# A change to a kernel

A Trainium2 kernel in Tile for eight cores. Each change is traced through the code before it is run; then its result is given, and at the end why.

## The inputs

From the reference program:

~~~python
kernel_name = 'mk_cond_seq_d2_seqx_r2_06de17'
~~~

The reference program's inputs, by name, type and shape, before any split over the cores:

~~~text
x: bfloat16 [8, 512, 512]
cond_2048: bfloat16 [8, 1024]
mask_BxSx1_fk1: bfloat16 [8, 512, 1]
L0_cond_ln_w: bfloat16 [512]
L0_cond_ln_b: bfloat16 [512]
L0_cond_Wq: bfloat16 [512, 512]
L0_cond_bq: bfloat16 [512]
L0_cond_Wk: bfloat16 [512, 512]
L0_cond_bk: bfloat16 [512]
L0_cond_Wv: bfloat16 [512, 512]
L0_cond_bv: bfloat16 [512]
L0_cond_W_emb: bfloat16 [1024, 1024]
L0_cond_b_emb: bfloat16 [1024]
L0_cond_ln2_w: bfloat16 [512]
L0_cond_ln2_b: bfloat16 [512]
L0_cond_W_out: bfloat16 [512, 512]
L0_cond_b_out: bfloat16 [512]
L1_cond_ln_g: bfloat16 [512]
L1_cond_ln_b: bfloat16 [512]
L1_cond_ada_w: bfloat16 [1536, 1024]
L1_cond_ada_b: bfloat16 [1536]
L1_cond_in_proj_w: bfloat16 [2048, 512]
L1_cond_conv_w: bfloat16 [1024, 4]
L1_cond_conv_b: bfloat16 [1024]
L1_cond_x_proj_w: bfloat16 [96, 1024]
L1_cond_dt_proj_w: bfloat16 [1024, 64]
L1_cond_dt_proj_b: bfloat16 [1024]
L1_cond_A_log: bfloat16 [1024, 16]
L1_cond_D_param: bfloat16 [1024]
L1_cond_out_proj_w: bfloat16 [512, 1024]
~~~

## The kernel

This version passes the check below.

~~~python
import concourse.bass as bass
import concourse.tile as tile
from concourse import mybir
from concourse.masks import make_identity
BF = mybir.dt.bfloat16
F32 = mybir.dt.float32
AF = mybir.ActivationFunctionType
ALU = mybir.AluOpType
AX = mybir.AxisListType
ET = mybir.EngineType
CORES = ("core_a", "core_b", "hbm")
EPS = 1e-5
N = 16
HALF = 256
NSPLIT = 3
REP = 48
NDA = 6
SET_EXP = "natural_log_exp_and_others"
def input_shard_spec():
    return {
        "x": (CORES, None, None),
        "cond_2048": (CORES, None),
        "mask_BxSx1_fk1": (CORES, None, None),
    }
def kernel(tc: tile.TileContext, ins: dict, outs: list) -> None:
    nc = tc.nc
    engines = {ET.Activation, ET.PE, ET.DVE, ET.Pool, ET.SP}
    with (
        tc.sbuf_pool(name="keep", bufs=1) as keep,
        tc.tile_pool(name="dr", bufs=1, space=bass.MemoryType.DRAM) as dr,
        tc.psum_pool(name="ps0", bufs=1) as ps0,
    ):
        with tc.sbuf_pool(name="early", bufs=1) as early, tc.psum_pool(name="ps", bufs=8) as ps:
            with tc.manual_schedule(engines=engines):
                env = front(tc, nc, ins, keep, early, ps, ps0, dr)
        with (
            tc.sbuf_pool(name="late", bufs=1, reuse_waits="tile") as late,
            tc.psum_pool(name="ps2", bufs=1, reuse_waits="tile") as ps2,
        ):
            with tc.manual_schedule(engines=engines):
                back(tc, nc, outs[0], keep, late, ps2, ps0, dr, env)
class Env:
    pass
def front(tc, nc, ins, keep, early, ps, ps0, dr):
    V, S, G, PE, SY = nc.vector, nc.scalar, nc.gpsimd, nc.tensor, nc.sync
    def mm_tile(shape, dt=F32, name="mm"):
        return ps.tile(shape, dt, name=name, tag="mm", bufs=7)
    x_sb = early.tile([128, 4, 512], BF, name="x_sb")
    x_ap = ins["x"].rearrange("b (i p) d -> p (b i) d", p=128)
    for i in range(4):
        (SY if i % 2 == 0 else S).dma_start(out=x_sb[:, i, :], in_=x_ap[:, i, :])
    rows_a = early.tile([16, 128], BF, name="rows_a")
    def vec_rows(eng, dst, nm):
        eng.dma_start(out=dst, in_=ins[nm].rearrange("(r f) -> r f", f=128))
    def row(nm, name, eng, lo=0, hi=512):
        t = early.tile([1, hi - lo], BF, name=name)
        eng.dma_start(out=t[:], in_=ins[nm][lo:hi].rearrange("(o f) -> o f", o=1))
        return t
    def load_w(nm, eng, kt, f):
        t = early.tile([128, kt, f], BF, name="w_" + nm)
        eng.dma_start(out=t[:], in_=ins[nm].rearrange("(k p) f -> p k f", p=128))
        return t
    vec_rows(SY, rows_a[0:4, :], "L0_cond_ln_w")
    vec_rows(S, rows_a[4:8, :], "L0_cond_ln_b")
    S.preload_act_table_set(SET_EXP)
    SY.dma_start(out=rows_a[8:16, :], in_=ins["cond_2048"].rearrange("b (r f) -> (b r) f", f=128))
    wk = load_w("L0_cond_Wk", SY, 4, 512)
    kv_rows = early.tile([2, 512], BF, name="kv_rows")
    kb_rows = early.tile([2, 512], BF, name="kb_rows")
    warm = early.tile([128, 512], BF, name="warm")
    V.memset(warm[:], 0.0)
    V.memset(kv_rows[:], 1.0)
    V.memset(kb_rows[:], 1.0)
    mrow = early.tile([1, 512], BF, name="mrow")
    mcol_bf = early.tile([128, 4], BF, name="mcol_bf")
    G.dma_start(out=mrow[:], in_=ins["mask_BxSx1_fk1"].rearrange("b t o -> (b o) t"))
    G.dma_start(out=kb_rows[1:2, :], in_=ins["L0_cond_bk"].rearrange("(o f) -> o f", o=1))
    G.dma_start(out=mcol_bf[:], in_=ins["mask_BxSx1_fk1"].rearrange("b (i p) o -> p (b i o)", p=128))
    wv = load_w("L0_cond_Wv", SY, 4, 512)
    bvB = early.tile([128, 512], BF, name="bvB")
    SY.dma_start(out=bvB[:], in_=ins["L0_cond_bv"][0:512].partition_broadcast(128))
    wq = load_w("L0_cond_Wq", SY, 4, 512)
    convw = early.tile([128, 8, 4], BF, name="convw")
    SY.dma_start(out=convw[:], in_=ins["L1_cond_conv_w"].rearrange("(e p) j -> p e j", p=128))
    bq_row = row("L0_cond_bq", "bq_row", SY)
    row_specs = [("L0_cond_b_emb", 8), ("L0_cond_ln2_w", 4), ("L0_cond_ln2_b", 4), ("L1_cond_ln_g", 4),
                 ("L1_cond_ln_b", 4), ("L1_cond_ada_b", 12), ("L1_cond_conv_b", 8), ("L1_cond_D_param", 8)]
    nb = sum(r for _, r in row_specs)
    rows_b = early.tile([nb, 128], BF, name="rows_b")
    off_b, o = {}, 0
    for nm, r in row_specs:
        off_b[nm] = (o, o + r)
        o += r
    for nm, _ in row_specs:
        vec_rows(SY, rows_b[off_b[nm][0]:off_b[nm][1], :], nm)
    wemb = load_w("L0_cond_W_emb", SY, 8, 1024)
    bo_row = row("L0_cond_b_out", "bo_row", SY)
    wout0 = load_w("L0_cond_W_out", SY, 4, 512)
    alog = early.tile([128, 8, N], BF, name="alog")
    SY.dma_start(out=alog[:], in_=ins["L1_cond_A_log"].rearrange("(e p) n -> p e n", p=128))
    dtw_n = early.tile([128, 8, 64], BF, name="dtw_n")
    SY.dma_start(out=dtw_n[:], in_=ins["L1_cond_dt_proj_w"].rearrange("(e p) r -> p e r", p=128))
    dtwT = keep.tile([97, 1024], BF, name="dtwT")
    V.memset(dtwT[64:96, :], 0.0)
    SY.dma_start(out=dtwT[96:97, :], in_=ins["L1_cond_dt_proj_b"].rearrange("(o f) -> o f", o=1))
    gate_row = early.tile([1, 512], BF, name="gate_row")
    SY.dma_start(out=gate_row[:], in_=ins["L1_cond_ada_b"][1024:1536].rearrange("(o f) -> o f", o=1))
    adaT = early.tile([128, 8, 1024], BF, name="adaT")
    adaG = early.tile([128, 8, 512], BF, name="adaG")
    SY.dma_start_transpose(out=adaT[:], in_=ins["L1_cond_ada_w"][0:1024, :])
    SY.dma_start_transpose(out=adaG[:], in_=ins["L1_cond_ada_w"][1024:1536, :])
    winT = keep.tile([128, 4, 2048], BF, name="winT")
    SY.dma_start_transpose(out=winT[:, :, 0:1024], in_=ins["L1_cond_in_proj_w"][0:1024, :])
    xpT = keep.tile([128, 8, 96], BF, name="xpT")
    SY.dma_start_transpose(out=xpT[:], in_=ins["L1_cond_x_proj_w"][:, :])
    SY.dma_start_transpose(out=winT[:, :, 1024:2048], in_=ins["L1_cond_in_proj_w"][1024:2048, :])
    ident = keep.tile([128, 128], BF, name="ident")
    make_identity(nc, ident[:])
    nhalf = keep.tile([128, 4], F32, name="nhalf")
    V.memset(nhalf[:], -0.5)
    eps_c = keep.tile([128, 1], F32, name="eps_c")
    V.memset(eps_c[:], EPS)
    ones_row = early.tile([1, 128], BF, name="ones_row")
    V.memset(ones_row[:], 1.0)
    ind2 = early.tile([128, 2], BF, name="ind2")
    V.memset(ind2[:], 0.0)
    V.memset(ind2[0:64, 0:1], 1.0)
    V.memset(ind2[64:128, 1:2], 1.0)
    att_bd = early.tile([128, 4, 128], BF, name="att_bd")
    G.memset(att_bd[:], 0.0)
    mcol = early.tile([128, 4], F32, name="mcol")
    G.tensor_copy(out=mcol[:], in_=mcol_bf[:])
    G.tensor_scalar(out=kv_rows[0:1, :], in0=mrow[:], scalar1=-1.0, scalar2=1.0e6, op0=ALU.add, op1=ALU.mult)
    xin = keep.tile([128, 8, 515], BF, name="xin")
    G.memset(xin[:, :, 0:3], 0.0)
    xd = keep.tile([97, 512], BF, name="xd")
    G.memset(xd[96:97, :], 1.0)
    pw = ps0.tile([128, 512], F32, name="pw", tag="acc", bufs=1)
    def fill(n):
        for _ in range(n):
            PE.matmul(pw[:], lhsT=warm[:, 0:128], rhs=warm[:], start=True, stop=True)
    fill(10)
    def stats(src, name):
        st = early.tile([128, 6], F32, name=name + "_st", tag="st", bufs=4)
        V.bn_stats(out=st[:], in_=src)
        mv = early.tile([128, 2], F32, name=name + "_mv", tag="mv", bufs=8)
        V.bn_aggr(out=mv[:], in_=st[:])
        return mv
    def rstd_act(mv, name):
        r = early.tile([128, 1], F32, name=name + "_r", tag="rstd", bufs=8)
        S.activation(out=r[:], in_=mv[:, 1:2], func=AF.Ln, bias=eps_c[:])
        S.activation(out=r[:], in_=r[:], func=AF.Exp, scale=-0.5)
        return r
    def rstd_pool(mv, name):
        r = early.tile([128, 1], F32, name=name + "_r", tag="rstd", bufs=8)
        V.tensor_scalar_add(out=mv[:, 1:2], in0=mv[:, 1:2], scalar1=EPS)
        G.tensor_tensor(out=r[:], in0=mv[:, 1:2], in1=nhalf[:, 0:1], op=ALU.pow)
        return r
    def hat(dst, src, mv, r):
        V.tensor_scalar(out=dst, in0=src, scalar1=mv[:, 0:1], scalar2=r[:], op0=ALU.subtract, op1=ALU.mult)
    xhat = early.tile([128, 4, 512], BF, name="xhat", tag="t2")
    xnT = early.tile([128, 4, 512], BF, name="xnT")
    pend = []
    for i in range(4):
        mv = stats(x_sb[:, i, :], f"ln1_{i}")
        pend.append((mv, rstd_act(mv, f"ln1_{i}")))
        if i >= 1:
            hat(xhat[:, i - 1, :], x_sb[:, i - 1, :], *pend[i - 1])
    hat(xhat[:, 3, :], x_sb[:, 3, :], *pend[3])
    pa = mm_tile([128, 16], BF, name="pa")
    PE.transpose(out=pa[:], in_=rows_a[:], identity=ident[0:16, 0:16])
    cols_a = keep.tile([128, 16], F32, name="cols_a")
    S.copy(out=cols_a[:], in_=pa[:])
    pts = [mm_tile([128, 512], BF, name="pt") for k in range(4)]
    for i in range(4):
        for k in range(4):
            PE.transpose(out=pts[k][:, i * 128:(i + 1) * 128], in_=xhat[:, i, k * 128:(k + 1) * 128], identity=ident[:])
        fill(3 if i < 3 else 4)
    for k in range(4):
        if k % 2 == 0:
            S.activation(out=xnT[:, k, :], in_=pts[k][:], func=AF.Identity, scale=cols_a[:, k:k + 1], bias=cols_a[:, 4 + k:5 + k])
        else:
            V.tensor_scalar(out=xnT[:, k, :], in0=pts[k][:], scalar1=cols_a[:, k:k + 1], scalar2=cols_a[:, 4 + k:5 + k],
                            op0=ALU.mult, op1=ALU.add)
    cnd = cols_a[:, 8:16]
    sg = keep.tile([128, 8], F32, name="sg")
    S.activation(out=sg[:], in_=cnd, func=AF.Exp, scale=-1.0)
    V.tensor_scalar_add(out=sg[:], in0=sg[:], scalar1=1.0)
    V.reciprocal(out=sg[:], in_=sg[:])
    sc_bf = keep.tile([128, 8], BF, name="sc_bf")
    V.tensor_tensor(out=sc_bf[:], in0=cnd, in1=sg[:], op=ALU.mult)
    dw = keep.tile([128, 8, 4, 128], BF, name="dw")
    dD = keep.tile([128, 8, 128], BF, name="dD")
    def conv_diag(e):
        G.tensor_tensor(out=dw[:, e], in0=ident[:].unsqueeze(1).to_broadcast([128, 4, 128]),
                        in1=convw[:, e, :].unsqueeze(2).to_broadcast([128, 4, 128]), op=ALU.mult)
    ek = early.tile([128, 4, 512], BF, name="ek", tag="t1")
    ksum = keep.tile([128, 4], F32, name="ksum")
    for j in range(4):
        pk = mm_tile([128, 512], name="pk")
        for k in range(4):
            PE.matmul(pk[:], lhsT=wk[:, k, j * 128:(j + 1) * 128], rhs=xnT[:, k, :], start=(k == 0), stop=False)
        PE.matmul(pk[:], lhsT=kb_rows[:, j * 128:(j + 1) * 128], rhs=kv_rows[:], start=False, stop=True)
        nm = early.tile([128, 1], F32, name="nm", tag="nm", bufs=4)
        V.tensor_reduce(out=nm[:], in_=pk[:], axis=AX.X, op=ALU.max, negate=True)
        S.activation(out=ek[:, j, :], in_=pk[:], func=AF.Exp, bias=nm[:], accum_out=ksum[:, j:j + 1])
    sc_rep = early.tile([128, 8, 128], BF, name="sc_rep")
    v_sb = early.tile([128, 4, 512], BF, name="v_sb")
    def values(i):
        pv = mm_tile([128, 512], name="pv")
        for k in range(4):
            PE.matmul(pv[:], lhsT=xnT[:, k, i * 128:(i + 1) * 128], rhs=wv[:, k, :], start=(k == 0), stop=(k == 3))
        V.tensor_tensor(out=v_sb[:, i, :], in0=pv[:], in1=bvB[:], op=ALU.add)
    ekT = early.tile([128, 4, 512], BF, name="ekT")
    def keys_t(i):
        pt = mm_tile([128, 512], BF, name="pt")
        for j in range(4):
            PE.transpose(out=pt[:, j * 128:(j + 1) * 128], in_=ek[:, j, i * 128:(i + 1) * 128], identity=ident[:])
        S.activation(out=ekT[:, i, :], in_=pt[:], func=AF.Copy, scale=mcol[:, i:i + 1])
    eq = early.tile([128, 4, 512], BF, name="eq", tag="t3")
    eqT = early.tile([128, 4, 512], BF, name="eqT")
    def queries(i):
        pq = mm_tile([128, 512], name="pq")
        for k in range(4):
            PE.matmul(pq[:], lhsT=xnT[:, k, i * 128:(i + 1) * 128], rhs=wq[:, k, :], start=(k == 0), stop=False)
        PE.matmul(pq[:], lhsT=ones_row[:], rhs=bq_row[:], start=False, stop=True)
        qm = early.tile([128, 8], F32, name="qm", tag="qm", bufs=2)
        pq3 = pq[:].rearrange("p (h d) -> p h d", d=64)
        V.tensor_reduce(out=qm[:], in_=pq3, axis=AX.X, op=ALU.max)
        qs = early.tile([128, 8, 64], F32, name="qs", tag="f32tmp", bufs=4)
        V.tensor_tensor(out=qs[:], in0=pq3, in1=qm[:].unsqueeze(2).to_broadcast([128, 8, 64]), op=ALU.subtract)
        S.activation(out=eq[:, i, :], in_=qs[:].rearrange("p h d -> p (h d)"), func=AF.Exp)
    rqs = {}
    def query_sums(hf):
        p = mm_tile([128, 2, 8], name="pqs")
        for q in range(2):
            i = 2 * hf + q
            for j in range(4):
                PE.matmul(p[:, q, 2 * j:2 * j + 2], lhsT=eqT[:, j, i * 128:(i + 1) * 128], rhs=ind2[:], start=True, stop=True)
        rq = early.tile([128, 2, 8], F32, name="rq", tag="rq", bufs=2)
        V.reciprocal(out=rq[:], in_=p[:])
        rqs[hf] = rq
    def queries_t(i):
        pt = mm_tile([128, 512], BF, name="pt")
        for j in range(4):
            PE.transpose(out=pt[:, j * 128:(j + 1) * 128], in_=eq[:, i, j * 128:(j + 1) * 128], identity=ident[:])
        S.copy(out=eqT[:, :, i * 128:(i + 1) * 128], in_=pt[:].rearrange("p (j t) -> p j t", j=4))
    for e in range(6):
        conv_diag(e)
    G.tensor_copy(out=sc_rep[:], in_=sc_bf[:].unsqueeze(2).to_broadcast([128, 8, 128]))
    for e in range(6, 8):
        conv_diag(e)
    values(0)
    queries(0)
    for i in range(4):
        keys_t(i)
    values(1)
    queries(1)
    values(2)
    queries_t(0)
    queries(2)
    values(3)
    queries_t(1)
    queries(3)
    queries_t(2)
    rk = keep.tile([128, 4], F32, name="rk")
    V.reciprocal(out=rk[:], in_=ksum[:])
    patt = mm_tile([128, 4, 128], name="patt")
    for j in range(4):
        for i in range(4):
            PE.matmul(patt[:, j, :], lhsT=ekT[:, i, j * 128:(j + 1) * 128], rhs=v_sb[:, i, j * 128:(j + 1) * 128],
                      start=(i == 0), stop=(i == 3))
    for lo in (0, 64):
        V.tensor_tensor(out=att_bd[lo:lo + 64, :, lo:lo + 64], in0=patt[lo:lo + 64, :, lo:lo + 64],
                        in1=rk[lo:lo + 64, :].unsqueeze(2).to_broadcast([64, 4, 64]), op=ALU.mult)
    queries_t(3)
    query_sums(0)
    pb = mm_tile([128, nb], BF, name="pb")
    PE.transpose(out=pb[:], in_=rows_b[:], identity=ident[0:nb, 0:nb])
    cols_b = keep.tile([128, nb], F32, name="cols_b")
    S.copy(out=cols_b[:], in_=pb[:])
    def colb(nm, a=0, b=None):
        lo, hi = off_b[nm]
        return cols_b[:, lo + a:(hi if b is None else lo + b)]
    def g_add1(ap):
        G.tensor_scalar(out=ap, in0=ap, scalar1=1.0, scalar2=1.0, op0=ALU.add, op1=ALU.mult)
    def cond_product(w, name):
        p = mm_tile([128, 8, REP], name=name)
        for m in range(8):
            for k in range(8):
                PE.matmul(p[:, m, :], lhsT=w[:, k, m * 128:(m + 1) * 128], rhs=sc_rep[:, k, 0:REP],
                          start=(k == 0), stop=(k == 7))
        return p[:, :, 0]
    pe_ = cond_product(wemb, "pe_")
    emb = keep.tile([128, 8], F32, name="emb")
    s2 = keep.tile([128, 4], F32, name="s2")
    b2 = keep.tile([128, 4], F32, name="b2")
    V.tensor_tensor(out=emb[:], in0=pe_, in1=colb("L0_cond_b_emb"), op=ALU.add)
    g_add1(emb[:, 0:4])
    G.tensor_tensor(out=s2[:], in0=emb[:, 0:4], in1=colb("L0_cond_ln2_w"), op=ALU.mult)
    G.tensor_tensor(out=b2[:], in0=emb[:, 0:4], in1=colb("L0_cond_ln2_b"), op=ALU.mult)
    G.tensor_tensor(out=b2[:], in0=b2[:], in1=emb[:, 4:8], op=ALU.add)
    yhat = early.tile([128, 4, 512], BF, name="yhat", tag="t2")
    yns = {}
    def attend(i, rstd):
        py = mm_tile([128, 512], name="py")
        for j in range(4):
            PE.matmul(py[:, j * 128:(j + 1) * 128], lhsT=eqT[:, j, i * 128:(i + 1) * 128], rhs=att_bd[:, j, :],
                      start=True, stop=True)
        y = early.tile([128, 512], BF, name="y", tag="y", bufs=2)
        V.tensor_tensor(out=y[:].rearrange("p (h d) -> p h d", d=64), in0=py[:].rearrange("p (h d) -> p h d", d=64),
                        in1=rqs[i // 2][:, i % 2, :].unsqueeze(2).to_broadcast([128, 8, 64]), op=ALU.mult)
        mv = stats(y[:], f"ln2_{i}")
        yns[i] = (y[:], mv, rstd(mv, f"ln2_{i}"))
    Aneg = keep.tile([128, 8, N], F32, name="Aneg")
    S.activation(out=Aneg[:], in_=alog[:], func=AF.Exp)
    attend(0, rstd_act)
    attend(1, rstd_act)
    query_sums(1)
    S.preload_act_table_set("silu_and_others")
    hat(yhat[:, 0, :], *yns[0])
    hat(yhat[:, 1, :], *yns[1])
    pad = cond_product(adaT, "pad")
    x1 = keep.tile([128, 4, 512], F32, name="x1")
    x1h = early.tile([128, 4, 512], BF, name="x1h", tag="t1")
    hT = early.tile([128, 4, 512], BF, name="hT", tag="t3")
    xn3T = keep.tile([128, 4, 512], BF, name="xn3T")
    pos, x1s = {}, {}
    def resid_start(i):
        pos[i] = mm_tile([128, 512], name="po")
        PE.matmul(pos[i][:], lhsT=ident[:], rhs=x_sb[:, i, :], start=True, stop=False)
        PE.matmul(pos[i][:], lhsT=ones_row[:], rhs=bo_row[:], start=False, stop=False)
    def hidden(hf):
        pt = mm_tile([128, 4, HALF], BF, name="pt")
        for k in range(4):
            for q in range(2):
                i = 2 * hf + q
                PE.transpose(out=pt[:, k, q * 128:(q + 1) * 128], in_=yhat[:, i, k * 128:(k + 1) * 128], identity=ident[:])
        for k in range(4):
            S.activation(out=hT[:, k, hf * HALF:(hf + 1) * HALF], in_=pt[:, k, :], func=AF.Silu,
                         scale=s2[:, k:k + 1], bias=b2[:, k:k + 1])
    def resid(i, now=True):
        po = pos[i]
        for k in range(4):
            PE.matmul(po[:], lhsT=hT[:, k, i * 128:(i + 1) * 128], rhs=wout0[:, k, :], start=False, stop=(k == 3))
        if now:
            resid_stats(i)
    def resid_stats(i):
        po = pos[i]
        mv = stats(po[:], f"ln3_{i}")
        x1s[i] = (mv, rstd_pool(mv, f"ln3_{i}"))
    def x1hat(i, eng):
        mv, r = x1s[i]
        if eng is V:
            hat(x1h[:, i, :], pos[i][:], mv, r)
        else:
            nmr = early.tile([128, 1], F32, name="nmr", tag="nmr", bufs=2)
            G.tensor_scalar(out=nmr[:], in0=mv[:, 0:1], scalar1=r[:], scalar2=-1.0, op0=ALU.mult, op1=ALU.mult)
            S.activation(out=x1h[:, i, :], in_=pos[i][:], func=AF.Identity, scale=r[:], bias=nmr[:])
    def keep_x1(i):
        S.copy(out=x1[:, i, :], in_=pos[i][:])
    s3 = keep.tile([128, 4], F32, name="s3")
    b3 = keep.tile([128, 4], F32, name="b3")
    def modulate(hf):
        pt = [mm_tile([128, 2, HALF], BF, name="pt") for _ in range(2)]
        for k in range(4):
            for q in range(2):
                i = 2 * hf + q
                PE.transpose(out=pt[k % 2][:, k // 2, q * 128:(q + 1) * 128], in_=x1h[:, i, k * 128:(k + 1) * 128], identity=ident[:])
        return pt
    def modulate_evac(hf, pt, both):
        tsl = slice(hf * HALF, (hf + 1) * HALF)
        for k in range(4):
            if both and k % 2 == 0:
                S.activation(out=xn3T[:, k, tsl], in_=pt[k % 2][:, k // 2, :], func=AF.Identity, scale=s3[:, k:k + 1], bias=b3[:, k:k + 1])
            else:
                V.tensor_scalar(out=xn3T[:, k, tsl], in0=pt[k % 2][:, k // 2, :], scalar1=s3[:, k:k + 1], scalar2=b3[:, k:k + 1],
                                op0=ALU.mult, op1=ALU.add)
    gate = keep.tile([128, 512], BF, name="gate")
    def make_gate():
        pg = ps0.tile([128, 512], F32, name="pg", tag="acc", bufs=1)
        for k in range(8):
            PE.matmul(pg[:], lhsT=sc_rep[:, k, :], rhs=adaG[:, k, :], start=(k == 0), stop=False)
        PE.matmul(pg[:], lhsT=ones_row[:], rhs=gate_row[:], start=False, stop=True)
        return lambda: S.copy(out=gate[:], in_=pg[:])
    hidden(0)
    G.tensor_tensor(out=dD[:], in0=ident[:].unsqueeze(1).to_broadcast([128, 8, 128]),
                    in1=colb("L1_cond_D_param").unsqueeze(2).to_broadcast([128, 8, 128]), op=ALU.mult)
    attend(2, rstd_pool)
    attend(3, rstd_pool)
    resid_start(0)
    resid_start(1)
    hat(yhat[:, 2, :], *yns[2])
    hat(yhat[:, 3, :], *yns[3])
    ada = keep.tile([128, 8], F32, name="ada")
    V.tensor_tensor(out=ada[:], in0=pad, in1=colb("L1_cond_ada_b", 0, 8), op=ALU.add)
    g_add1(ada[:, 4:8])
    G.tensor_tensor(out=s3[:], in0=ada[:, 4:8], in1=colb("L1_cond_ln_g"), op=ALU.mult)
    G.tensor_tensor(out=b3[:], in0=ada[:, 4:8], in1=colb("L1_cond_ln_b"), op=ALU.mult)
    G.tensor_tensor(out=b3[:], in0=b3[:], in1=ada[:, 0:4], op=ALU.add)
    resid(0)
    resid(1)
    hidden(1)
    resid_start(2)
    resid_start(3)
    pdw = mm_tile([64, 1024], BF, name="pdw")
    for e in range(8):
        PE.transpose(out=pdw[:, e * 128:(e + 1) * 128], in_=dtw_n[:, e, :], identity=ident[:])
    x1hat(0, V)
    x1hat(1, V)
    S.copy(out=dtwT[0:64, :], in_=pdw[:])
    pm = modulate(0)
    modulate_evac(0, pm, True)
    resid(2)
    resid(3, False)
    u = keep.tile([128, 8, 512], BF, name="u")
    sz = keep.tile([128, 8, 512], BF, name="sz")
    B_t = keep.tile([128, 4, N], BF, name="B_t")
    def in_proj(alloc, e2, hf, eng):
        t0 = hf * HALF
        pi = alloc([128, 2, HALF], name="pi")
        for q in range(2):
            e = 2 * e2 + q
            for k in range(4):
                PE.matmul(pi[:, q, :], lhsT=winT[:, k, e * 128:(e + 1) * 128], rhs=xn3T[:, k, t0:t0 + HALF],
                          start=(k == 0), stop=(k == 3))
        dst = xin[:, 2 * e2:2 * e2 + 2, 3 + t0:3 + t0 + HALF]
        if eng is V:
            return [("V", lambda: V.tensor_copy(out=dst, in_=pi[:]))]
        return [("S", lambda: S.copy(out=dst, in_=pi[:]))]
    def conv(alloc, e2, hf, func):
        t0 = hf * HALF
        pc = alloc([128, 2, HALF], name="pc")
        for q in range(2):
            e = 2 * e2 + q
            for j in range(4):
                PE.matmul(pc[:, q, :], lhsT=dw[:, e, j, :], rhs=xin[:, e, t0 + j:t0 + j + HALF],
                          start=(j == 0), stop=(j == 3))
        return [("S", lambda e=2 * e2 + q, q=q: S.activation(
            out=u[:, e, t0:t0 + HALF], in_=pc[:, q, :], func=func, bias=colb("L1_cond_conv_b", e, e + 1))) for q in range(2)]
    def z_proj(alloc, e2, hf, func):
        t0 = hf * HALF
        pz = alloc([128, 2, HALF], name="pz")
        for q in range(2):
            e = 2 * e2 + q
            for k in range(4):
                PE.matmul(pz[:, q, :], lhsT=winT[:, k, 1024 + e * 128:1024 + (e + 1) * 128], rhs=xn3T[:, k, t0:t0 + HALF],
                          start=(k == 0), stop=(k == 3))
        return [("S", lambda: S.activation(out=sz[:, 2 * e2:2 * e2 + 2, t0:t0 + HALF], in_=pz[:], func=func))]
    def x_proj(alloc, hf):
        t0 = hf * HALF
        px = alloc([96, HALF], name="px")
        for e in range(8):
            PE.matmul(px[:], lhsT=xpT[:, e, :], rhs=u[:, e, t0:t0 + HALF], start=(e == 0), stop=(e == 7))
        return [("V", lambda: V.tensor_copy(out=xd[0:96, t0:t0 + HALF], in_=px[:]))]
    def b_cols(alloc, hf):
        pB = alloc([128, 2, 32], BF, name="pB")
        for q in range(2):
            tb = 2 * hf + q
            PE.transpose(out=pB[:, q, :], in_=xd[64:96, tb * 128:(tb + 1) * 128], identity=ident[64:96, 64:96])
        return [("V", lambda: V.tensor_copy(out=B_t[:, 2 * hf:2 * hf + 2, :], in_=pB[:, :, 0:16]))]
    def run(fs):
        for _, f in fs:
            f()
    run(in_proj(mm_tile, 0, 0, V))
    run(in_proj(mm_tile, 1, 0, S))
    resid_stats(3)
    x1hat(2, V)
    x1hat(3, S)
    G.tensor_scalar(out=Aneg[:], in0=Aneg[:], scalar1=-1.0, scalar2=1.0, op0=ALU.mult, op1=ALU.mult)
    run(conv(mm_tile, 0, 0, AF.Silu))
    keep_x1(0)
    run(in_proj(mm_tile, 2, 0, V))
    run(conv(mm_tile, 1, 0, AF.Silu))
    keep_x1(1)
    run(in_proj(mm_tile, 3, 0, V))
    run(conv(mm_tile, 2, 0, AF.Silu))
    run(conv(mm_tile, 3, 0, AF.Silu))
    keep_x1(2)
    keep_x1(3)
    run(z_proj(mm_tile, 0, 0, AF.Silu))
    run(x_proj(mm_tile, 0))
    dt_sb = keep.tile([128, 8, 512], F32, name="dt_sb")
    def dt_proj(alloc, e2, hf):
        t0 = hf * HALF
        pd = alloc([128, 2, HALF], name="pd")
        for q in range(2):
            e = 2 * e2 + q
            PE.matmul(pd[:, q, :], lhsT=dtwT[:, e * 128:(e + 1) * 128], rhs=xd[:, t0:t0 + HALF], start=True, stop=True)
        return [("S", lambda: S.activation(out=dt_sb[:, 2 * e2:2 * e2 + 2, t0:t0 + HALF], in_=pd[:], func=AF.Softplus))]
    env = Env()
    env.__dict__.update({k: v for k, v in locals().items() if k != "env"})
    env.cscr = [dr.tile([N, HALF], BF, name=f"cscr{hf}") for hf in range(2)]
    SY.dma_start(out=env.cscr[0][:], in_=xd[80:96, 0:HALF])
    run(b_cols(mm_tile, 0))
    pm = modulate(1)
    S.preload_act_table_set("softplus")
    for e2 in range(4):
        run(dt_proj(mm_tile, e2, 0))
    S.preload_act_table_set(SET_EXP)
    modulate_evac(1, pm, False)
    env.gate_evac = make_gate()
    return env
def back(tc, nc, out, keep, late, ps, ps0, dr, env):
    V, S, G, PE, SY = nc.vector, nc.scalar, nc.gpsimd, nc.tensor, nc.sync
    ident, xd, B_t, Aneg, dt_sb, u, sz, dD, gate, x1 = (
        getattr(env, k) for k in ("ident", "xd", "B_t", "Aneg", "dt_sb", "u", "sz", "dD", "gate", "x1"))
    def mm_tile(shape, dt=F32, name="mm"):
        return ps.tile(shape, dt, name=name, tag="mm", bufs=2)
    def acc_tile(shape, dt=F32, name="acc"):
        return ps0.tile(shape, dt, name=name, tag="acc", bufs=1)
    turn = [0]
    def any_tile(shape, dt=F32, name="any"):
        turn[0] += 1
        return (acc_tile if turn[0] % 2 else mm_tile)(shape, dt, name=name)
    dB = late.tile([128, 4, N, 128], BF, name="dB")
    Cb = late.tile([128, N, 512], BF, name="Cb")
    dA_bufs = [late.tile([128, 1024], F32, name=f"dA{r}") for r in range(NDA)]
    yz = late.tile([128, 8, 512], BF, name="yz")
    hl = late.tile([128, 8, N], BF, name="hl")
    cw = late.tile([128, 8, N], BF, name="cw")
    ex0 = late.tile([128, 8, N], F32, name="ex0")
    mine = late.tile([128, 4, 512], BF, name="mine")
    every = [late.tile([128, 8, 512], BF, name=f"every{g}")[:] for g in range(2)]
    every.insert(0, env.winT[:].rearrange("p k f -> p (k f)").rearrange("p (r f) -> p r f", r=8))
    E0 = 8 - NSPLIT
    woT = late.tile([128, 8, 512], BF, name="woT")
    def clear_first(b):
        G.memset(b[:].rearrange("p (n t) -> p n t", t=HALF)[:, :, 0:1], 0.0)
    def load_c(hf):
        t0 = hf * HALF
        for h in range(2):
            SY.dma_start(out=Cb[:, 8 * h:8 * h + 8, t0:t0 + HALF], in_=env.cscr[hf][8 * h:8 * h + 8, :].partition_broadcast(128))
    def diag_b(eng, tb, g):
        eng.tensor_tensor(out=dB[:, tb, 4 * g:4 * g + 4, :], in0=ident[:].unsqueeze(1).to_broadcast([128, 4, 128]),
                          in1=B_t[:, tb, 4 * g:4 * g + 4].unsqueeze(2).to_broadcast([128, 4, 128]), op=ALU.mult)
    dtuT = {}
    dtus = {}
    def make_dtu(eng, gi):
        e, t0, tl = groups[gi]
        dtu = late.tile([128, HALF], BF, name="dtu", tag="dtu", bufs=4)
        eng.tensor_tensor(out=dtu[:, 0:tl], in0=dt_sb[:, e, t0:t0 + tl], in1=u[:, e, t0:t0 + tl], op=ALU.mult)
        dtus[gi] = dtu
    def prep(gi, eng):
        e, t0, tl = groups[gi]
        dtu = dtus.pop(gi)
        ptu = mm_tile([128, HALF], BF, name="ptu")
        for q in range(tl // 128):
            PE.transpose(out=ptu[:, q * 128:(q + 1) * 128], in_=dtu[:, q * 128:(q + 1) * 128], identity=ident[:])
        t = late.tile([128, 2, 128], BF, name="dtuT", tag="dtuT", bufs=4)
        dst, src = t[:, 0:tl // 128, :], ptu[:, 0:tl].rearrange("p (a b) -> p a b", b=128)
        if eng is V:
            V.tensor_copy(out=dst, in_=src)
        else:
            S.copy(out=dst, in_=src)
        dtuT[e, t0] = t
    def carry(lo, hi):
        G.tensor_tensor(out=cw[:, lo:hi, :], in0=ex0[:, lo:hi, :], in1=hl[:, lo:hi, :], op=ALU.mult)
    def start_decay(t0):
        V.tensor_tensor(out=ex0[:], in0=Aneg[:], in1=dt_sb[:, :, t0:t0 + 1].to_broadcast([128, 8, N]), op=ALU.mult)
        S.activation(out=ex0[:], in_=ex0[:], func=AF.Exp)
    groups = [(e, 0, HALF) for e in range(8)]
    groups += [(e, HALF, HALF if e < E0 else 128) for e in range(8)]
    groups += [(e, HALF + 128, 128) for e in range(E0, 8)]
    pieces, first_piece, last_piece = [], {}, {}
    for gi, (e, t0, tl) in enumerate(groups):
        nn = 1024 // tl
        first_piece[gi] = len(pieces)
        for n0 in range(0, N, nn):
            pieces.append((gi, e, t0, tl, n0, nn))
        last_piece[gi] = len(pieces) - 1
    K = len(pieces)
    k_b = first_piece[8]
    first_small = first_piece[8 + E0]
    pbbs, hcs, pys, hs = {}, {}, {}, {}
    def prep_at(gi):
        return first_piece[gi] - 6
    def exps(k):
        gi, e, t0, tl, n0, nn = pieces[k]
        da = dA_bufs[k % NDA][:].rearrange("p (n t) -> p n t", t=tl)
        if first_small <= k < first_small + NDA:
            G.memset(da[:, :, 0:1], 0.0)
        for q in range(nn):
            S.activation(out=da[:, q, 1:tl], in_=dt_sb[:, e, t0 + 1:t0 + tl], func=AF.Exp, scale=Aneg[:, e, n0 + q:n0 + q + 1])
    def bmm(k):
        gi, e, t0, tl, n0, nn = pieces[k]
        pbb = ps.tile([128, 1024], F32, name="pbb", tag="big", bufs=2)
        pbbs[k] = pbb
        pb3 = pbb[:].rearrange("p (n t) -> p n t", t=tl)
        carry = t0 > 0
        nq = nn // 2
        tb0 = t0 // 128
        for g in range(2):
            ns = slice(g * nq, (g + 1) * nq)
            for b in reversed(range(tl // 128)):
                PE.matmul(pb3[:, ns, b * 128:(b + 1) * 128], lhsT=dtuT[e, t0][:, b, :],
                          rhs=dB[:, tb0 + b, n0 + g * nq:n0 + (g + 1) * nq, :], start=True, stop=not (carry and b == 0))
            if carry:
                PE.matmul(pb3[:, ns, 0], lhsT=ident[:], rhs=cw[:, e, n0 + g * nq:n0 + (g + 1) * nq], start=False, stop=True)
    def scan(k):
        gi, e, t0, tl, n0, nn = pieces[k]
        h = late.tile([128, 1024], BF, name="h", tag="h", bufs=6)
        V.tensor_tensor_scan(out=h[:], data0=dA_bufs[k % NDA][:], data1=pbbs.pop(k)[:], initial=0.0, op0=ALU.mult, op1=ALU.add)
        h3 = h[:].rearrange("p (n t) -> p n t", t=tl)
        hc = late.tile([128, 1024], BF, name="hc", tag="hc", bufs=4)
        hcs[k] = hc[:].rearrange("p (n t) -> p n t", t=tl)
        (V if k == K - 1 else G).tensor_tensor(out=hcs[k], in0=h3, in1=Cb[:, n0:n0 + nn, t0:t0 + tl], op=ALU.mult)
        hs[k] = h3
    def save_state(k):
        gi, e, t0, tl, n0, nn = pieces[k]
        h3 = hs.pop(k)
        if t0 + tl < 512:
            S.copy(out=hl[:, e, n0:n0 + nn], in_=h3[:, :, tl - 1])
    def ysum(k):
        gi, e, t0, tl, n0, nn = pieces[k]
        if k == first_piece[gi]:
            pys[gi] = ps.tile([128, HALF], F32, name="py", tag="py", bufs=1)
            PE.matmul(pys[gi][:, 0:tl], lhsT=dD[:, e, :], rhs=u[:, e, t0:t0 + tl], start=True, stop=False)
        py = pys[gi][:, 0:tl]
        hc = hcs.pop(k)
        for q in range(nn):
            PE.matmul(py, lhsT=ident[:], rhs=hc[:, q, :], start=False, stop=(k == last_piece[gi] and q == nn - 1))
    def gated(gi):
        e, t0, tl = groups[gi]
        V.tensor_tensor(out=yz[:, e, t0:t0 + tl], in0=pys[gi][:, 0:tl], in1=sz[:, e, t0:t0 + tl], op=ALU.mult)
    accs = {}
    def project(i, es, alloc=acc_tile):
        if i not in accs:
            accs[i] = alloc([128, 512], name="po2")
        for e in es:
            PE.matmul(accs[i][:], lhsT=yz[:, e, i * 128:(i + 1) * 128], rhs=woT[:, e, :], start=(e == 0), stop=(e == 7))
    def finish(i):
        V.tensor_tensor(out=mine[:, i, :], in0=accs.pop(i)[:], in1=x1[:, i, :], op=ALU.add)
    def gather(g, lo, nt):
        with tc.collective(replica_groups=[list(range(8))], shared_outs=[every[g]], sems=1) as cc:
            (recv,) = cc.sems
            cc.remote_dma_broadcast_einops(every[g], mine[:, lo:lo + nt, :].rearrange("p i d -> p (i d)"),
                                           remote_sem=recv, repeat="R p f -> S p R f")
            cc.wait_inc(recv, 16, acquire=[every[g]])
        for r in range(8):
            SY.dma_start(out=out[r, lo * 128:(lo + nt) * 128, :].rearrange("(i p) d -> p i d", p=128),
                         in_=every[g][:, r, :].rearrange("p (i d) -> p i d", d=512))
    def act_silu(parts, first=True, last=None):
        def f():
            if first:
                S.preload_act_table_set("silu_and_others")
            for ap in parts:
                S.activation(out=ap, in_=ap, func=AF.Silu)
            if last:
                S.preload_act_table_set(last)
        return f
    def dt_a():
        return [("S", lambda: S.preload_act_table_set("softplus"))] + [x for e2 in range(3) for x in env.dt_proj(acc_tile if e2 == 2 else mm_tile, e2, 1)]
    def dt_b():
        return [("A", f) for _, f in env.dt_proj(mm_tile, 3, 1)] + [("A", lambda: S.preload_act_table_set(SET_EXP))]
    def x_rest():
        SY.dma_start(out=env.cscr[1][:], in_=xd[80:96, HALF:512])
        load_c(1)
        return env.b_cols(mm_tile, 1)
    pe_work, act_work = {}, {}
    seq = [lambda: env.in_proj(any_tile, 0, 1, V), lambda: env.in_proj(any_tile, 1, 1, V),
           lambda: env.in_proj(any_tile, 2, 1, V), lambda: env.conv(any_tile, 0, 1, AF.Identity),
           lambda: env.in_proj(any_tile, 3, 1, V), lambda: env.conv(any_tile, 1, 1, AF.Identity),
           lambda: env.conv(any_tile, 2, 1, AF.Identity), lambda: env.conv(any_tile, 3, 1, AF.Identity),
           lambda: env.z_proj(any_tile, 1, 0, AF.Copy),
           lambda: env.z_proj(any_tile, 2, 0, AF.Copy), lambda: env.z_proj(any_tile, 3, 0, AF.Copy)]
    for i, f in enumerate(seq):
        pe_work[i] = f
    KS = len(seq) + 1
    act_work[KS] = [act_silu([sz[:, 2:8, 0:HALF], u[:, :, HALF:512]], last=SET_EXP)]
    pe_work[KS + 3] = lambda: env.x_proj(mm_tile, 1)
    pe_work[KS + 6] = dt_a
    pe_work[KS + 7] = lambda: dt_b() + x_rest()
    for i in range(4):
        pe_work[KS + 9 + i] = lambda i=i: env.z_proj(any_tile, i, 1, AF.Copy)
    act_work[k_b] = [act_silu([sz[:, :, HALF:512]], last=SET_EXP)]
    dve_work, pool_work = {}, {}
    for g in range(4):
        for q in range(2):
            (pool_work if q else dve_work).setdefault(KS + 10 + 2 * g, []).append(
                lambda g=g, q=q: diag_b(G if q else V, 2 + q, g))
    dve_work.setdefault(KS + 17, []).append(lambda: V.tensor_tensor(
        out=woT[:], in0=woT[:], in1=gate[:].unsqueeze(1).to_broadcast([128, 8, 512]), op=ALU.mult))
    act_work.setdefault(KS + 10, []).append(lambda: start_decay(HALF))
    pool_work.setdefault(k_b - 4, []).append(lambda: carry(0, 6))
    pool_work.setdefault(k_b + 6, []).append(lambda: carry(6, 8))
    act_work.setdefault(last_piece[15] - 3, []).append(lambda: start_decay(HALF + 128))
    for e in range(E0, 8):
        pool_work.setdefault(last_piece[e + 8] + 2, []).append(lambda e=e: carry(e, e + 1))
    due = {last_piece[gi] + 2: gi for gi in range(len(groups))}
    after = {}
    def at(k, *fs):
        after.setdefault(k, []).extend(fs)
    last = last_piece
    for i in range(2):
        at(last[7] + 3 + 3 * i, lambda i=i: project(i, range(0, 4)))
        at(last[7] + 4 + 3 * i, lambda i=i: project(i, range(4, 8)))
        at(last[7] + 5 + 3 * i, lambda i=i: finish(i))
    at(last[7] + 9, lambda: gather(0, 0, 2))
    at(last[12] + 3, lambda: project(2, range(0, E0)))
    for e in range(E0, 8):
        at(last[8 + e] + 2, lambda e=e: project(2, [e]))
    at(last[15] + 3, lambda: finish(2), lambda: gather(1, 2, 1))
    at(last[15] + 2, lambda: project(3, range(0, E0), mm_tile))
    for j, e in enumerate(range(E0, 7)):
        at(last[16 + j] + 2, lambda e=e: project(3, [e]))
    load_c(0)
    SY.dma_start_transpose(out=woT[:], in_=env.ins["L1_cond_out_proj_w"][:, :])
    for b in dA_bufs[0:3]:
        clear_first(b)
    for g in range(2, 4):
        for tb in range(2):
            diag_b(G, tb, g)
    for b in dA_bufs[3:]:
        clear_first(b)
    for tb in range(2):
        diag_b(V, tb, 0)
    make_dtu(V, 0)
    prep(0, V)
    for tb in range(2):
        diag_b(V, tb, 1)
    AH = NDA - 1
    for k in range(AH):
        exps(k)
        if k == 0:
            env.gate_evac()
    bmm(0)
    evac_act, evac = [], []
    for k in range(K + 3):
        for gi in range(1, len(groups)):
            if max(0, first_piece[gi] - 10) == k and gi:
                make_dtu(G, gi)
            if prep_at(gi) == k:
                prep(gi, S)
        if k + 1 < K:
            bmm(k + 1)
        if k == 1:
            prep(1, S)
        if 0 <= k - 2 < K:
            ysum(k - 2)
        if k + AH < K:
            exps(k + AH)
        if 0 <= k - 1 < K:
            save_state(k - 1)
        for f in evac_act:
            f()
        old, evac = evac, (pe_work[k]() if k in pe_work else [])
        evac_act = [f for eng, f in evac if eng == "S"]
        for eng, f in evac:
            if eng == "A":
                f()
        for f in act_work.get(k, []) + pool_work.get(k, []):
            f()
        if k < K:
            scan(k)
        for eng, f in old:
            if eng == "V":
                f()
        for f in dve_work.get(k, []):
            f()
        if k in due:
            gated(due[k])
        for f in after.get(k, []):
            f()
    project(3, [7])
    finish(3)
    gather(2, 3, 1)
~~~

## The check

Each version is built for the chip and then run in the instruction-level simulator with its race detector on. The run must end, and the outputs must be finite and agree with the reference within bounds. A version can fail by a data race, a semaphore race, a deadlock, NaN or inf, wrong values, a read of memory that it has not written, or a refusal by the build. The simulator fills memory that was never written with NaN and refuses most reads of bytes that still belong to an earlier tile. Tile gives a tile its slot at its first write; tiles of one tag take their slots in the order in which the code first writes them, while other ready work may be reordered; a deadlock over slots is found when the kernel is built.

## Change 1, to the kernel above

~~~diff
--- before.py
+++ after.py
@@ -205,7 +205,7 @@
         V.tensor_reduce(out=nm[:], in_=pk[:], axis=AX.X, op=ALU.max, negate=True)
         S.activation(out=ek[:, j, :], in_=pk[:], func=AF.Exp, bias=nm[:], accum_out=ksum[:, j:j + 1])
     sc_rep = early.tile([128, 8, 128], BF, name="sc_rep")
-    v_sb = early.tile([128, 4, 512], BF, name="v_sb")
+    v_sb = early.tile([128, 4, 512], BF, name="v_sb", tag="t4")
     def values(i):
         pv = mm_tile([128, 512], name="pv")
         for k in range(4):
@@ -217,13 +217,15 @@
         for j in range(4):
             PE.transpose(out=pt[:, j * 128:(j + 1) * 128], in_=ek[:, j, i * 128:(i + 1) * 128], identity=ident[:])
         S.activation(out=ekT[:, i, :], in_=pt[:], func=AF.Copy, scale=mcol[:, i:i + 1])
-    eq = early.tile([128, 4, 512], BF, name="eq", tag="t3")
+    eq = early.tile([128, 4, 512], BF, name="eq")
     eqT = early.tile([128, 4, 512], BF, name="eqT")
     def queries(i):
         pq = mm_tile([128, 512], name="pq")
         for k in range(4):
             PE.matmul(pq[:], lhsT=xnT[:, k, i * 128:(i + 1) * 128], rhs=wq[:, k, :], start=(k == 0), stop=False)
         PE.matmul(pq[:], lhsT=ones_row[:], rhs=bq_row[:], start=False, stop=True)
+        return pq
+    def query_exp(i, pq):
         qm = early.tile([128, 8], F32, name="qm", tag="qm", bufs=2)
         pq3 = pq[:].rearrange("p (h d) -> p h d", d=64)
         V.tensor_reduce(out=qm[:], in_=pq3, axis=AX.X, op=ALU.max)
@@ -250,35 +252,6 @@
     G.tensor_copy(out=sc_rep[:], in_=sc_bf[:].unsqueeze(2).to_broadcast([128, 8, 128]))
     for e in range(6, 8):
         conv_diag(e)
-    values(0)
-    queries(0)
-    for i in range(4):
-        keys_t(i)
-    values(1)
-    queries(1)
-    values(2)
-    queries_t(0)
-    queries(2)
-    values(3)
-    queries_t(1)
-    queries(3)
-    queries_t(2)
-    rk = keep.tile([128, 4], F32, name="rk")
-    V.reciprocal(out=rk[:], in_=ksum[:])
-    patt = mm_tile([128, 4, 128], name="patt")
-    for j in range(4):
-        for i in range(4):
-            PE.matmul(patt[:, j, :], lhsT=ekT[:, i, j * 128:(j + 1) * 128], rhs=v_sb[:, i, j * 128:(j + 1) * 128],
-                      start=(i == 0), stop=(i == 3))
-    for lo in (0, 64):
-        V.tensor_tensor(out=att_bd[lo:lo + 64, :, lo:lo + 64], in0=patt[lo:lo + 64, :, lo:lo + 64],
-                        in1=rk[lo:lo + 64, :].unsqueeze(2).to_broadcast([64, 4, 64]), op=ALU.mult)
-    queries_t(3)
-    query_sums(0)
-    pb = mm_tile([128, nb], BF, name="pb")
-    PE.transpose(out=pb[:], in_=rows_b[:], identity=ident[0:nb, 0:nb])
-    cols_b = keep.tile([128, nb], F32, name="cols_b")
-    S.copy(out=cols_b[:], in_=pb[:])
     def colb(nm, a=0, b=None):
         lo, hi = off_b[nm]
         return cols_b[:, lo + a:(hi if b is None else lo + b)]
@@ -291,18 +264,9 @@
                 PE.matmul(p[:, m, :], lhsT=w[:, k, m * 128:(m + 1) * 128], rhs=sc_rep[:, k, 0:REP],
                           start=(k == 0), stop=(k == 7))
         return p[:, :, 0]
-    pe_ = cond_product(wemb, "pe_")
-    emb = keep.tile([128, 8], F32, name="emb")
-    s2 = keep.tile([128, 4], F32, name="s2")
-    b2 = keep.tile([128, 4], F32, name="b2")
-    V.tensor_tensor(out=emb[:], in0=pe_, in1=colb("L0_cond_b_emb"), op=ALU.add)
-    g_add1(emb[:, 0:4])
-    G.tensor_tensor(out=s2[:], in0=emb[:, 0:4], in1=colb("L0_cond_ln2_w"), op=ALU.mult)
-    G.tensor_tensor(out=b2[:], in0=emb[:, 0:4], in1=colb("L0_cond_ln2_b"), op=ALU.mult)
-    G.tensor_tensor(out=b2[:], in0=b2[:], in1=emb[:, 4:8], op=ALU.add)
     yhat = early.tile([128, 4, 512], BF, name="yhat", tag="t2")
     yns = {}
-    def attend(i, rstd):
+    def attend(i, rstd, late=None):
         py = mm_tile([128, 512], name="py")
         for j in range(4):
             PE.matmul(py[:, j * 128:(j + 1) * 128], lhsT=eqT[:, j, i * 128:(i + 1) * 128], rhs=att_bd[:, j, :],
@@ -310,20 +274,18 @@
         y = early.tile([128, 512], BF, name="y", tag="y", bufs=2)
         V.tensor_tensor(out=y[:].rearrange("p (h d) -> p h d", d=64), in0=py[:].rearrange("p (h d) -> p h d", d=64),
                         in1=rqs[i // 2][:, i % 2, :].unsqueeze(2).to_broadcast([128, 8, 64]), op=ALU.mult)
-        mv = stats(y[:], f"ln2_{i}")
-        yns[i] = (y[:], mv, rstd(mv, f"ln2_{i}"))
-    Aneg = keep.tile([128, 8, N], F32, name="Aneg")
-    S.activation(out=Aneg[:], in_=alog[:], func=AF.Exp)
-    attend(0, rstd_act)
-    attend(1, rstd_act)
-    query_sums(1)
-    S.preload_act_table_set("silu_and_others")
-    hat(yhat[:, 0, :], *yns[0])
-    hat(yhat[:, 1, :], *yns[1])
-    pad = cond_product(adaT, "pad")
+        ys[i] = y
+        if late is None:
+            ystats(i)
+    ys = {}
+    def ystats(i):
+        mv = stats(ys[i][:], f"ln2_{i}")
+        yns[i] = (ys[i][:], mv, rstd_pool(mv, f"ln2_{i}"))
+    s2 = keep.tile([128, 4], F32, name="s2")
+    b2 = keep.tile([128, 4], F32, name="b2")
     x1 = keep.tile([128, 4, 512], F32, name="x1")
     x1h = early.tile([128, 4, 512], BF, name="x1h", tag="t1")
-    hT = early.tile([128, 4, 512], BF, name="hT", tag="t3")
+    hT = early.tile([128, 4, 512], BF, name="hT", tag="t4")
     xn3T = keep.tile([128, 4, 512], BF, name="xn3T")
     pos, x1s = {}, {}
     def resid_start(i):
@@ -383,36 +345,6 @@
             PE.matmul(pg[:], lhsT=sc_rep[:, k, :], rhs=adaG[:, k, :], start=(k == 0), stop=False)
         PE.matmul(pg[:], lhsT=ones_row[:], rhs=gate_row[:], start=False, stop=True)
         return lambda: S.copy(out=gate[:], in_=pg[:])
-    hidden(0)
-    G.tensor_tensor(out=dD[:], in0=ident[:].unsqueeze(1).to_broadcast([128, 8, 128]),
-                    in1=colb("L1_cond_D_param").unsqueeze(2).to_broadcast([128, 8, 128]), op=ALU.mult)
-    attend(2, rstd_pool)
-    attend(3, rstd_pool)
-    resid_start(0)
-    resid_start(1)
-    hat(yhat[:, 2, :], *yns[2])
-    hat(yhat[:, 3, :], *yns[3])
-    ada = keep.tile([128, 8], F32, name="ada")
-    V.tensor_tensor(out=ada[:], in0=pad, in1=colb("L1_cond_ada_b", 0, 8), op=ALU.add)
-    g_add1(ada[:, 4:8])
-    G.tensor_tensor(out=s3[:], in0=ada[:, 4:8], in1=colb("L1_cond_ln_g"), op=ALU.mult)
-    G.tensor_tensor(out=b3[:], in0=ada[:, 4:8], in1=colb("L1_cond_ln_b"), op=ALU.mult)
-    G.tensor_tensor(out=b3[:], in0=b3[:], in1=ada[:, 0:4], op=ALU.add)
-    resid(0)
-    resid(1)
-    hidden(1)
-    resid_start(2)
-    resid_start(3)
-    pdw = mm_tile([64, 1024], BF, name="pdw")
-    for e in range(8):
-        PE.transpose(out=pdw[:, e * 128:(e + 1) * 128], in_=dtw_n[:, e, :], identity=ident[:])
-    x1hat(0, V)
-    x1hat(1, V)
-    S.copy(out=dtwT[0:64, :], in_=pdw[:])
-    pm = modulate(0)
-    modulate_evac(0, pm, True)
-    resid(2)
-    resid(3, False)
     u = keep.tile([128, 8, 512], BF, name="u")
     sz = keep.tile([128, 8, 512], BF, name="sz")
     B_t = keep.tile([128, 4, N], BF, name="B_t")
@@ -462,24 +394,104 @@
     def run(fs):
         for _, f in fs:
             f()
+    values(0)
+    query_exp(0, queries(0))
+    for i in range(4):
+        keys_t(i)
+    values(1)
+    query_exp(1, queries(1))
+    values(2)
+    queries_t(0)
+    values(3)
+    queries_t(1)
+    rk = keep.tile([128, 4], F32, name="rk")
+    V.reciprocal(out=rk[:], in_=ksum[:])
+    patt = mm_tile([128, 4, 128], name="patt")
+    for j in range(4):
+        for i in range(4):
+            PE.matmul(patt[:, j, :], lhsT=ekT[:, i, j * 128:(j + 1) * 128], rhs=v_sb[:, i, j * 128:(j + 1) * 128],
+                      start=(i == 0), stop=(i == 3))
+    query_sums(0)
+    pb = mm_tile([128, nb], BF, name="pb")
+    PE.transpose(out=pb[:], in_=rows_b[:], identity=ident[0:nb, 0:nb])
+    cols_b = keep.tile([128, nb], F32, name="cols_b")
+    S.copy(out=cols_b[:], in_=pb[:])
+    pq2 = queries(2)
+    for lo in (0, 64):
+        V.tensor_tensor(out=att_bd[lo:lo + 64, :, lo:lo + 64], in0=patt[lo:lo + 64, :, lo:lo + 64],
+                        in1=rk[lo:lo + 64, :].unsqueeze(2).to_broadcast([64, 4, 64]), op=ALU.mult)
+    Aneg = keep.tile([128, 8, N], F32, name="Aneg")
+    S.activation(out=Aneg[:], in_=alog[:], func=AF.Exp)
+    S.preload_act_table_set("silu_and_others")
+    attend(0, rstd_pool)
+    attend(1, rstd_pool)
+    pe_ = cond_product(wemb, "pe_")
+    pq3 = queries(3)
+    hat(yhat[:, 0, :], *yns[0])
+    emb = keep.tile([128, 8], F32, name="emb")
+    V.tensor_tensor(out=emb[:], in0=pe_, in1=colb("L0_cond_b_emb"), op=ALU.add)
+    hat(yhat[:, 1, :], *yns[1])
+    g_add1(emb[:, 0:4])
+    G.tensor_tensor(out=s2[:], in0=emb[:, 0:4], in1=colb("L0_cond_ln2_w"), op=ALU.mult)
+    G.tensor_tensor(out=b2[:], in0=emb[:, 0:4], in1=colb("L0_cond_ln2_b"), op=ALU.mult)
+    G.tensor_tensor(out=b2[:], in0=b2[:], in1=emb[:, 4:8], op=ALU.add)
+    G.tensor_tensor(out=dD[:], in0=ident[:].unsqueeze(1).to_broadcast([128, 8, 128]),
+                    in1=colb("L1_cond_D_param").unsqueeze(2).to_broadcast([128, 8, 128]), op=ALU.mult)
+    G.tensor_scalar(out=Aneg[:], in0=Aneg[:], scalar1=-1.0, scalar2=1.0, op0=ALU.mult, op1=ALU.mult)
+    hidden(0)
+    S.preload_act_table_set(SET_EXP)
+    query_exp(2, pq2)
+    query_exp(3, pq3)
+    resid_start(0)
+    resid_start(1)
+    pad = cond_product(adaT, "pad")
+    ada = keep.tile([128, 8], F32, name="ada")
+    V.tensor_tensor(out=ada[:], in0=pad, in1=colb("L1_cond_ada_b", 0, 8), op=ALU.add)
+    g_add1(ada[:, 4:8])
+    G.tensor_tensor(out=s3[:], in0=ada[:, 4:8], in1=colb("L1_cond_ln_g"), op=ALU.mult)
+    G.tensor_tensor(out=b3[:], in0=ada[:, 4:8], in1=colb("L1_cond_ln_b"), op=ALU.mult)
+    G.tensor_tensor(out=b3[:], in0=b3[:], in1=ada[:, 0:4], op=ALU.add)
+    resid(0)
+    resid(1)
+    queries_t(2)
+    queries_t(3)
+    S.preload_act_table_set("silu_and_others")
+    query_sums(1)
+    pdw = mm_tile([64, 1024], BF, name="pdw")
+    for e in range(8):
+        PE.transpose(out=pdw[:, e * 128:(e + 1) * 128], in_=dtw_n[:, e, :], identity=ident[:])
+    x1hat(0, V)
+    x1hat(1, V)
+    pm = modulate(0)
+    attend(2, rstd_pool, V)
+    modulate_evac(0, pm, True)
+    S.copy(out=dtwT[0:64, :], in_=pdw[:])
+    ystats(2)
+    attend(3, rstd_pool, V)
+    resid_start(2)
     run(in_proj(mm_tile, 0, 0, V))
+    ystats(3)
+    hat(yhat[:, 2, :], *yns[2])
     run(in_proj(mm_tile, 1, 0, S))
-    resid_stats(3)
-    x1hat(2, V)
-    x1hat(3, S)
-    G.tensor_scalar(out=Aneg[:], in0=Aneg[:], scalar1=-1.0, scalar2=1.0, op0=ALU.mult, op1=ALU.mult)
     run(conv(mm_tile, 0, 0, AF.Silu))
+    hat(yhat[:, 3, :], *yns[3])
     keep_x1(0)
     run(in_proj(mm_tile, 2, 0, V))
+    hidden(1)
+    keep_x1(1)
     run(conv(mm_tile, 1, 0, AF.Silu))
-    keep_x1(1)
+    resid_start(3)
     run(in_proj(mm_tile, 3, 0, V))
+    resid(2)
     run(conv(mm_tile, 2, 0, AF.Silu))
+    resid(3)
+    x1hat(2, V)
     run(conv(mm_tile, 3, 0, AF.Silu))
+    x1hat(3, V)
+    run(z_proj(mm_tile, 0, 0, AF.Silu))
+    run(x_proj(mm_tile, 0))
     keep_x1(2)
     keep_x1(3)
-    run(z_proj(mm_tile, 0, 0, AF.Silu))
-    run(x_proj(mm_tile, 0))
     dt_sb = keep.tile([128, 8, 512], F32, name="dt_sb")
     def dt_proj(alloc, e2, hf):
         t0 = hf * HALF
~~~

### Trace

1. Hunks in order.
 - `v_sb` gets tag "t4".
 - `eq` loses tag "t3" and stands alone.
 - `queries` now returns its PSUM tile `pq`. `query_exp(i, pq)` does the max, subtract and Exp.
 - The block from `values(0)` to the `cols_b` copy is removed at its old place.
 - The `emb`/`s2`/`b2` block is removed.
 - `attend` gains `late`, and its statistics move to `ystats`, which always uses `rstd_pool`.
 - The `Aneg`, attend and `pad` lines are removed. `s2` and `b2` are declared early, and `hT` goes to tag "t4".
 - The block from `hidden(0)` to `resid(3, False)` is removed.
 - One long sequence after `run` reissues all of it in a new order.

2. SBUF tags. Before, "t3" held `eq` and `hT`, and `v_sb` was alone. Now "t4" holds `v_sb` and `hT`, and `eq` is alone. All three are [128, 4, 512] BF, 4096 bytes per partition, so the total is still two slots. `nmr` is no longer written, since both late `x1hat` calls pass `V`. Space does not grow.

3. Does `hT` take the "t4" slot while `v_sb` is still needed? `v_sb` is last read by the `patt` matmuls. `hT` is first written in `hidden(0)`, well after them in the code, so the slot is free in order. "t1" (`ek`, then `x1h`): the last `keys_t` precedes `x1hat(0, V)`. "t2" (`xhat`, then `yhat`): the input transposes precede the first `hat(yhat...)`. None of the three inverts.

4. PSUM tag "mm", 7 slots. The question is whether the deferred tiles overfill it. Live sets in code order:
 - `patt`, then a `query_sums(0)` tile and `pb`, each evacuated at once. `pq2` makes {patt, pq2}.
 - The `att_bd` writes free `patt`. `py` for 0 and 1 come and go. `pe_` and `pq3` make {pq2, pe_, pq3}; the `emb` add frees `pe_`.
 - The `hidden(0)` tile makes 3 live, then goes. `query_exp(2, pq2)` and `query_exp(3, pq3)` leave none.
 - `resid_start(0)` and `resid_start(1)` make {po0, po1}; `pad` makes 3 until the `ada` add. Then `queries_t(2)`, `queries_t(3)` and `query_sums(1)` each peak at 3.
 - `pdw` makes 3, `modulate(0)` adds two for 5, and the `py` of `attend(2)` makes 6. This is the peak.
 - `modulate_evac` and the `dtwT` copy leave {po0, po1}. `py` of 3 goes; `resid_start(2)` makes 3; each in_proj or conv tile adds one.
 - `keep_x1(0)`, `keep_x1(1)` and `resid_start(3)` leave {po2, po3}, plus one passing tile at a time. `keep_x1(2)` and `keep_x1(3)` empty it.
 Six of seven is enough if any free slot may be taken.

5. Would strict rotation matter? The tile seven after `po0` is reached before `keep_x1(0)`: po0, po1, pad, two transposes, pqs, pdw, then pm0. In the passing order, `po0`, `po1`, the `hidden(1)` tile, `po2`, `po3`, `pdw`, `pm0`, then `pm1` is also the eighth, while `keep_x1(0)` came later. Rotation would have locked that version, so slots come from whatever is free, and step 4's count governs.

6. Small ringed SBUF tags. `y` bufs=2: `attend(2)` needs y0 or y1 free, and their last readers, `hat(yhat[:, 0])` and `hat(yhat[:, 1])`, precede `hidden(0)`. `attend(3)` takes the other. `qm` bufs=2: qm2 follows the last read of qm0. `qs` has 4 for 4. `rq` has 2 for 2, both kept. `mv` and `rstd` have 8: ln1 four, ln2_0, ln2_1, ln3_0, ln3_1, then ln2_2 reuses a dead ln1 slot. No ring waits on a later instruction.

7. Query path. `queries_t(0)` and `queries_t(1)` follow their `query_exp`. `query_sums(0)` reads `eqT` columns 0–255, both written. `queries_t(2)` and `queries_t(3)` follow `query_exp(2)` and `query_exp(3)`; `query_sums(1)` follows them and sets `rqs[1]` before `attend(2)`. `attend(0)` needs `att_bd` and `rqs[0]`, both before it. `pq3` inside `query_exp` is local and does not disturb the outer `pq3`. Every read has its writer.

8. Deferred statistics. `attend(0, rstd_pool)` has `late=None` and calls `ystats(0)`; `ys` and `ystats` are bound before any call. `attend(2, rstd_pool, V)` skips it; `ystats(2)` follows, then `hat(yhat[:, 2])`. The same holds for 3, and `hidden(1)` comes after both hats. The Pool `pow` reads SBUF `mv` and `nhalf` only, so Pool touches no PSUM.

9. `pos` groups. `resid_start(i)` opens with `start=True`, and `resid(i)` adds later with `start=False`. Could another group's clear fall between? The Trainium skill's PSUM page says the clear covers the 2 KiB bank and written quadrants. Each `pos[i]` is 512 fp32, a full bank, held from opening to `keep_x1`. No other tile is in it. `resid(2)` follows `resid_start(2)` and `hidden(1)`; `resid(3)` follows `resid_start(3)`. Both now run the statistics, so `x1s[2]` and `x1s[3]` exist before `x1hat`.

10. Activation tables. The skill's ScalarE page warns that a function missing from the active set gives a wrong result with no fault. Order: `query_exp(0)`, `query_exp(1)` and the `Aneg` Exp under the exp set; silu preload; `hidden(0)` Silu; `SET_EXP` preload; the two Exp of `query_exp(2)` and `query_exp(3)`; silu preload; then Identity, copies, conv Silu, `hidden(1)` Silu, `z_proj` Silu; then softplus. No Ln remains after the first silu preload, because `rstd_act` is no longer used for ln2. Every function meets its set.

11. Conditioning values. `cols_b` is copied before `emb`, `dD`, `s2`, `ada` and the conv bias. `s2` and `b2` are complete on Pool before `hidden(0)` in the code; `s3` and `b3` before `modulate_evac(0)`. `Aneg` is negated once, since the old Pool line is removed. `dtwT[0:64]` is copied before `dt_proj`. `in_proj` 0 follows `modulate_evac(0)`, and `conv` e2 follows its `in_proj` in all four cases. `modulate(1)` follows both late `x1hat` calls.

12. Can the in-order queues lock? Each cross-engine producer named in steps 3 to 11 stands earlier in the code than its consumer, so no queue waits on something behind it. Tile derives the waits, and no semaphore line is altered. `back` finds every name it takes from `env`.

13. The riskiest new access is the pair of long-held tiles `pq2` and `pq3`, with the 6-tile peak at `attend(2)`. It is closed by `bufs=7` and by `query_exp(3, pq3)` standing before `resid_start(0)`. No fault was found; the forecast is a pass.

Verdict before the run: it passes the check (chance of passing: 88 in 100).

### Result

The version passed the check.

## Why change 1 passed

A near version produced NaN or inf:

~~~text
concourse.bass_interp.WorkerFailure: Worker process crashed during simulation: 1 (exit code 1), 2 (exit code 1), 3 (exit code 1), 4 (exit code 1), 5 (exit code 1), 6 (exit code 1), 7 (exit code 1), 8 (exit code 1)
Worker 1 raised bass_rust.NonfiniteError: h_1097 has 6912 nan elements, 5.2734375%
(The other workers' errors are in this exception's `raised`, and on stderr.)
~~~

From that version to this one:

~~~diff
--- before.py
+++ after.py
@@ -438,4 +438,5 @@
     G.tensor_tensor(out=dD[:], in0=ident[:].unsqueeze(1).to_broadcast([128, 8, 128]),
                     in1=colb("L1_cond_D_param").unsqueeze(2).to_broadcast([128, 8, 128]), op=ALU.mult)
+    G.tensor_scalar(out=Aneg[:], in0=Aneg[:], scalar1=-1.0, scalar2=1.0, op0=ALU.mult, op1=ALU.mult)
     hidden(0)
     S.preload_act_table_set(SET_EXP)
~~~

The change takes the only negation of `Aneg` out of its old place, between `x1hat(3, S)` and the first `conv`, and must issue it again. `S.activation(out=Aneg[:], in_=alog[:], func=AF.Exp)` leaves a positive rate. The line re-added before `hidden(0)` multiplies by `scalar1=-1.0` and then by `scalar2=1.0`, both with `ALU.mult`, so the sign flips once.

`exps` in `back` uses it as the scale: `func=AF.Exp, scale=Aneg[:, e, n0 + q:n0 + q + 1]` on `dt_sb`, which is a softplus and so not negative. With a negative rate the factor is at most 1 and the scan decays; `start_decay` depends on the same sign.

The near version differs only by lacking that line. The factors that its `exps` writes are at least 1, so `tensor_tensor_scan` multiplies growth along each segment of the row; only the cleared first column of a segment stays 0. The message names `h_1097`, the scan's output tile, with 6912 NaN, 5.2734375% of its 128 × 1024 = 131072 elements. Overflow to infinity, then NaN, is the likely route; the message does not print the intermediate values.

The deciding rule comes from the code's arithmetic: the recurrence needs exp of a negative product. No ordering rule is involved.

On a chip. No chip run of this version is shown, and a pass in the simulator leaves that open.

The trace in hindsight. The forecast was right. Step 11 decided the point that the near version exposes: "`Aneg` is negated once". It gave only the removal of the old line as the reason, which rules out a second negation; it did not quote the re-added line or follow the sign into `exps` and the scan. Step 13 ranked the PSUM tiles as the riskiest access, with a peak of six of seven, and the recount agrees; the near version failed on the sign. The pass settles that the kernel builds with this slot order, as steps 4 and 5 concluded, and that no ring of step 6 locks.

To carry over. When a block is removed and reissued in a new order, check that each in-place update, such as a sign flip on a tile used later as an exponent's scale, is issued exactly once between its writer and its first reader.
